# A change to a kernel

A Trainium2 kernel in raw Bass for eight cores. Each change is traced through the code before it is run; then its result is given, and at the end why.

## The inputs

From the reference program:

~~~python
kernel_name = 'mk_macaron_d1_jaxref_r8_2299a0'
~~~

The reference program's inputs, by name, type and shape, before any split over the cores:

~~~text
L0_attn_x: float32 [4, 1024, 128]
L0_attn_Wq: float32 [128, 128]
L0_attn_bq: float32 [128]
L0_attn_Wk: float32 [128, 128]
L0_attn_bk: float32 [128]
L0_attn_Wv: float32 [128, 128]
L0_attn_bv: float32 [128]
L0_attn_Wo: float32 [128, 128]
L0_attn_bo: float32 [128]
L0_ffn_Wg: float32 [128, 8]
L0_ffn_bg: float32 [8]
L0_ffn_W1: float32 [8, 128, 512]
L0_ffn_b1: float32 [8, 512]
L0_ffn_W2: float32 [8, 512, 128]
L0_ffn_b2: float32 [8, 128]
~~~

## The kernel

This version passes the check below. Parts that the changes do not touch are left out, as marked.

~~~python
from contextlib import ExitStack
import numpy as np
import concourse.bass as bass
import concourse.mybir as mybir
F32 = mybir.dt.float32
F32R = mybir.dt.float32r
U32 = mybir.dt.uint32
ALU = mybir.AluOpType
ACT = mybir.ActivationFunctionType
AX = mybir.AxisListType
P = 128
D = 128
B, S = 4, 1024
CORES = 8
CORES_PER_SEQ = CORES // B
OWN = S // CORES_PER_SEQ
TILES = S // P
EPS = 1e-5
E = 8
F = 512
HC = F // P
CH = 512
CT = CH // P
W_RING = 4
H_RING = 2
C_RING = 4
SPLIT_AHEAD = 3
GATE_AT = 1
BIASES = E * HC + E
OWN_FIRST = HC + 1
BUSY_FFN = 4, 12
BUSY_LOGITS, BUSY_HIDDEN = 3, 2
BUSY = {("max", 0, OWN_FIRST): 5, ("turn_xn", 1): 7, ("project", 1): 3, ("turn_max",): 6}
BUSY |= {("max", 0, n): 2 for n in range(13, 16)} | {("max", 1, n): 1 if n % 4 else 3 for n in range(16)}
BUSY_DEN = 13
UNIT = 2
LAG = 2
H, DH = 16, 8
HG = 4
G = H // HG
SLOT = P // HG
ROWS = SLOT // DH
PARTS = ROWS - 1
SUM_ROW = 1
KT = S // P
QT = OWN // P
HALF = 512
PAIR = 2
RING = 7
QUERY, KEY, QUERY_SWAPPED, KEY_SWAPPED, VALUE = range(5)
MATS = 5
ATT_LOADS = 5 + G
SCALE = 1.0 / float(np.sqrt(DH))
C_ID, C_IOTA = 0, P
C_MB2 = P + CT * E
C_SLOT = C_MB2 + 1
C_END = C_SLOT + HG
def wait(eng, sem, n):
    if n > 0:
        eng.wait_ge(sem, n)
def three_pass(pe, out, lhs, rhs, start, stop, passes=range(3)):
    pairs = ((0, 0), (1, 0), (0, 1))
    for n in passes:
        a, b = pairs[n]
        ins = pe.matmul(out, lhs[a], rhs[b], start=start and n == 0, stop=stop and n == len(pairs) - 1)
    return ins
class Scope:
    def __init__(self, nc, ctx, tag):
        self.nc, self.ctx, self.tag = nc, ctx, tag
    def sb(self, name, shape, dt=F32):
        return self.ctx.enter_context(self.nc.sbuf_tensor(f"{self.tag}_{name}", shape, dt))
    def psum(self, name, shape):
        return self.ctx.enter_context(self.nc.psum_tensor(f"{self.tag}_{name}", shape, F32))
    def sem(self, name):
        return self.ctx.enter_context(self.nc.semaphore(f"{self.tag}_{name}"))
class Kept:
    def __init__(self, nc, ctx):
# ... lines 78 to 80 left out
        self.ident = self.cst[:, C_ID:C_ID + P]
# ... lines 82 to 90 left out
        self.xn_t = self.turned[:, 0:2, :]
# ... lines 92 to 103 left out
        self.xn = k.sb("xn", [P, QT, D])
# ... lines 105 to 113 left out
        self.att_w_split = k.sem("att_w_split")
# ... lines 115 to 117 left out
        self.xn_ready = k.sem("xn_ready")
        self.xhi_ready = k.sem("xhi_ready")
# ... lines 120 to 125 left out
        self.own_placed = [k.sem(f"own_placed{j}") for j in range(HG)]
def part(h):
    return slice(h * OWN, (h + 1) * OWN)
def att_statistics(dve, kept, h):
    base = 2 * QT * h
    for t in range(QT):
        at = slice(h * OWN + t * P, h * OWN + (t + 1) * P)
        dve.bn_stats(kept.att_stats[:, t, :], kept.x_all[:, at]).then_inc(kept.ln_step, 1)
    dve.wait_ge(kept.ln_step, base + QT)
    for t in range(QT):
        dve.bn_aggr(kept.att_mean_var[:, t, :], kept.att_stats[:, t, :]).then_inc(kept.ln_step, 1)
    dve.wait_ge(kept.ln_step, base + 2 * QT)
    dve.tensor_scalar(kept.att_var_eps[:, :], kept.att_mean_var[:, :, 1], EPS, None, ALU.add).then_inc(kept.var_ready, 1)
def att_root(pool, kept, h):
    pool.wait_ge(kept.var_ready, h + 1)
    pool.tensor_tensor(kept.att_rstd[:, :], kept.att_var_eps[:, :], kept.half_power[:, :], ALU.pow).then_inc(kept.rstd_ready, 1)
def att_normalise(dve, kept, h):
    dve.wait_ge(kept.rstd_ready, h + 1)
    for t in range(QT):
        at = slice(h * OWN + t * P, h * OWN + (t + 1) * P)
        dve.tensor_scalar(kept.xn[:, t, :], kept.x_all[:, at], kept.att_mean_var[:, t, 0:1],
                          kept.att_rstd[:, t:t + 1], ALU.subtract, ALU.mult).then_inc(kept.xn_ready, 1)
def project(pe, kept, out, m, h):
    if h == 1:
        return pe.matmul(out, kept.att_w_raw[:, m, :], kept.xn_others, start=True, stop=True)
    return three_pass(pe, out, [w[:, m, :] for w in kept.att_w], [kept.xn_t[:, p, part(h)] for p in range(2)], True, True)
def rotate(dve, kept, m, h, made, swapped, filled, read):
    a, b = kept.low[m][:, part(h)].bitcast(F32), kept.raw[m][:, part(h)]
    high = kept.high[m][:, part(h)]
    for table, (out, bank, w) in enumerate(((a, made, m), (b, swapped, m + 2))):
        dve.wait_ge(*filled[table])
        dve.scalar_tensor_tensor(out, bank, kept.b_qk[:, w:w + 1], kept.rope[:, table, part(h)],
                                 ALU.add, ALU.mult).then_inc(read[table][0], 1)
    for sem, n in read:
# ... lines 160 to 163 left out
    dve.wait_ge(kept.sum_ready[m], h + 1)
    dve.tensor_tensor(kept.low[m][:, part(h)], b, high.bitcast(F32), ALU.subtract).then_inc(kept.low_ready[m], 1)
def keep_busy(pe, out, left, right, n):
    for _ in range(n):
        pe.matmul(out, left, right, start=True, stop=True)
def slot_rows(kept, n):
    return kept.cst[:, C_SLOT:C_SLOT + HG].unsqueeze(2).to_broadcast([P, HG, n])
def place_queries(sp, kept, out, g, done):
    rows = slice(g * P // ROWS, (g + 1) * P // ROWS)
    for r, p in enumerate((kept.high, kept.high, kept.low)):
        sp.dma_start(out[r::ROWS, :].bitcast(F32), p[QUERY][rows, :].bitcast(F32)).then_inc(done, 16)
def place_keys(sp, kept, out, g, j, h, done, low_waited=None):
    rows = slice((g * HG + j) * DH, (g * HG + j + 1) * DH)
    for r, p in ((0, kept.high), (2, kept.high), (1, kept.low)):
        if p is kept.low and low_waited is not None:
            sp.wait_ge(*low_waited)
        sp.dma_start(out[j * SLOT + r:(j + 1) * SLOT:ROWS, j, :].bitcast(F32),
                     p[KEY][rows, part(h)].bitcast(F32)).then_inc(done, 16)
def ffn_phase(nc, tag, kept, n_tokens, ffn, first, c_dram, out_dram):
    NCH = n_tokens // CH
    LAST = NCH * E - 1
    x_all, ident, w_hi, w_lo, xn_t = kept.x_all, kept.ident, kept.w_hi, kept.w_lo, kept.xn_t
    iota = kept.cst[:, C_IOTA:C_IOTA + CT * E].rearrange("p (t e) -> p t e", e=E)
    with ExitStack() as ctx:
# ... lines 188 to 194 left out
        y_part = ph.sb("y_part", [P, 2, CH])
        y_sum = ph.sb("y_sum", [P, NCH, CH])
        stats = ph.sb("stats", [P, CT, 6])
        mean_var = ph.sb("mean_var", [P, CT, 2])
        var_eps = ph.sb("var_eps", [P, CT])
        rstd = ph.sb("rstd", [P, CT])
        xn = kept.xn
        xn_whole = ph.sb("xn_whole", [P, CH])
        top = ph.sb("top", [P, CT, 8])
        top_at = ph.sb("top_at", [P, CT, 8], U32)
        top_atf = ph.sb("top_atf", [P, CT, 2])
        shifted = ph.sb("shifted", [P, CT, E + 1])
        e_logit = ph.sb("e_logit", [P, CT, E + 1])
        e_sum = ph.sb("e_sum", [P, CT])
        e_two = ph.sb("e_two", [P, CT])
# ... lines 210 to 218 left out
        y_ps = ph.psum("y_ps", [P, 2, CH])
        t_ps = ph.psum("t_ps", [P, CH])
        g_bank = ph.psum("g_bank", [P, CH])
        def own_bank(n):
            return h_ps[:, n, :] if n < HC else g_bank[:, :]
        g_ps = g_bank[:, 0:CT * E].rearrange("p (t e) -> p t e", e=E)
        loaded = ph.sem("loaded")
        x_first = ph.sem("x_first")
# ... lines 227 to 234 left out
        rstd_ready = ph.sem("rstd_ready")
        xn_ready = ph.sem("xn_ready")
        t_filled = ph.sem("t_filled")
        t_drained = ph.sem("t_drained")
        xhi_ready = ph.sem("xhi_ready")
        xlo_ready = ph.sem("xlo_ready")
        g_filled = ph.sem("g_filled")
        shift_ready = ph.sem("shift_ready")
        logit_read = ph.sem("logit_read")
        swapped_read = ph.sem("swapped_read")
        swapped_filled = ph.sem("swapped_filled")
        exp_ready = ph.sem("exp_ready")
        comb_ready = ph.sem("comb_ready")
        h_filled = ph.sem("h_filled")
# ... lines 249 to 260 left out
        LOADS = 4
        FILLED = 4 * first
        t_uses = [("xn", -1), ("gate", -1)]
        for k in range(NCH):
            more = k + 1 < NCH
            t_uses += [("xn", k)] * more + [("gate", k)] * more + [("y", k)] * more
        t_uses += [("att_xn", NCH), ("att_key", NCH), ("att_query", NCH)] * first + [("y", NCH - 1)]
        def t_use(what, k):
            return t_uses.index((what, k))
        UNITS = HC // UNIT
        def unit(n):
            return slice(n * UNIT, (n + 1) * UNIT)
        def added(i):
            k, e = divmod(i, E)
            return k * (E - 1) + e
        def tokens(k):
            return slice(k * CH, (k + 1) * CH)
        def bodies(body):
            for k in range(NCH):
                body(k, first_chunk=k == 0, last=k == NCH - 1)
        block = ctx.enter_context(nc.Block())
        @block.sync
        def _(sp):
            def store_rows(k):
                sp.wait_ge(t_drained, t_use("gate", k - 1) + 1)
                sp.dma_start(c_dram[k], c_rows[:, :]).then_inc(c_stored, 16)
                sp.wait_ge(c_stored, 16 * (k + 1))
            def widen(i):
                k, e = divmod(i, E)
                if i >= C_RING:
                    sp.wait_ge(y_scaled, i - C_RING + 1)
                sp.dma_start(c_wide[:, i % C_RING, :], c_dram[k][e, :].partition_broadcast(P)).then_inc(c_copied[i % C_RING], 16)
            if first:
# ... lines 294 to 321 left out
                sp.dma_start(kept.att_w_raw, ffn["W"].rearrange("m d n -> d m n")).then_inc(kept.att_loaded, 16)
                for i in range(C_RING, NCH * E):
                    if i % E == 0:
                        store_rows(i // E)
                    widen(i)
                sp.wait_ge(kept.first_filled, 2)
                sp.wait_ge(kept.low_ready[KEY], 1)
                for j in range(HG):
                    if j == -(-OWN_FIRST // QT):
                        sp.wait_ge(kept.low_ready[QUERY], 1)
                        place_queries(sp, kept, kept.first_query, 0, kept.query_placed[0])
                    place_keys(sp, kept, kept.own_keys, 0, j, 0, kept.own_placed[j])
            else:
                store_rows(0)
                for i in range(E):
                    widen(i)
                sp.wait_ge(t_drained, t_use("y", 0) + 1)
                sp.dma_start(out_dram.rearrange("(t p) d -> p t d", p=P),
                             x_all[:, tokens(0)].rearrange("p (t d) -> p t d", d=D)).then_inc(stored, 16)
                sp.wait_ge(stored, 16)
        @block.gpsimd
        def _(pool):
            if first:
                pool.memset(kept.wo[:, :, :], 0.0).then_inc(filled, 1)
                pool.memset(kept.half_power[:, :], -0.5).then_inc(filled, 1)
                pool.memset(kept.e_base[:, :, :], float(np.e)).then_inc(filled, 1)
                pool.memset(kept.ones_row[:, :], 1.0).then_inc(filled, 1)
                pool.memset(kept.first_query[:, :].bitcast(F32), 0.0).then_inc(kept.first_filled, 1)
                pool.wait_ge(filled, FILLED)
            def root(k):
                pool.wait_ge(var_ready, k + 1)
                pool.tensor_tensor(rstd[:, :], var_eps[:, :], kept.half_power[:, :], ALU.pow).then_inc(rstd_ready, 1)
            def exponential(k):
                pool.wait_ge(shift_ready, 2 * (k + 1))
                pool.tensor_tensor(e_logit[:, :, :], kept.e_base[:, :, :], shifted[:, :, :], ALU.pow).then_inc(exp_ready, 1)
            root(0)
            for k in range(1, NCH):
                root(k)
                exponential(k)
            if first:
                att_root(pool, kept, 0)
        @block.vector
        def _(dve):
            steps = [0]
            def step(ins):
                ins.then_inc(dve_step, 1)
                steps[0] += 1
            def settled():
                dve.wait_ge(dve_step, steps[0])
            def layernorm_stats(k):
                for t in range(CT):
                    step(dve.bn_stats(stats[:, t, :], x_all[:, k * CH + t * P:k * CH + (t + 1) * P]))
                settled()
                for t in range(CT):
                    step(dve.bn_aggr(mean_var[:, t, :], stats[:, t, :]))
                settled()
                dve.tensor_scalar(var_eps[:, :], mean_var[:, :, 1], EPS, None, ALU.add).then_inc(var_ready, 1)
            def layernorm_apply(k):
                dve.wait_ge(rstd_ready, k + 1)
                for t in range(CT):
                    dve.tensor_scalar(xn[:, t, :], x_all[:, k * CH + t * P:k * CH + (t + 1) * P], mean_var[:, t, 0:1],
                                      rstd[:, t:t + 1], ALU.subtract, ALU.mult).then_inc(xn_ready, 1)
            def transposed_low(k):
                dve.wait_ge(xhi_ready, k + 1)
                dve.tensor_tensor(xn_t[:, 1, tokens(k)], xn_whole[:, :], xn_t[:, 0, tokens(k)].bitcast(F32),
                                  ALU.subtract).then_inc(xlo_ready, 1)
            def wide(ap, n=E):
                return ap.unsqueeze(2).to_broadcast([P, CT, n])
            def gate_shift(k):
                dve.wait_ge(g_filled, k + 1)
                for t in range(CT):
                    step(dve.max(top[:, t, :], g_ps[:, t, :]))
                settled()
                dve.tensor_tensor(shifted[:, :, 0:E], g_ps[:, :, :], wide(top[:, :, 0]), ALU.subtract).then_inc(shift_ready, 1)
                dve.tensor_tensor(shifted[:, :, E], top[:, :, 1], top[:, :, 0], ALU.subtract).then_inc(shift_ready, 1)
            def gate_places(k):
                for t in range(CT):
                    step(dve.max_index(top_at[:, t, :], top[:, t, :], g_ps[:, t, :]))
                settled()
                dve.tensor_copy(top_atf[:, :, :], top_at[:, :, 0:2]).then_inc(logit_read, 1)
                dve.wait_ge(logit_read, k + 1)
                step(dve.tensor_tensor(hit[:, :, :, :], iota.unsqueeze(2).to_broadcast([P, CT, 2, E]),
                                       top_atf[:, :, :].unsqueeze(3).to_broadcast([P, CT, 2, E]), ALU.is_equal))
            def gate_weights(k):
                dve.wait_ge(exp_ready, k + 1)
                settled()
                step(dve.tensor_reduce(e_sum[:, :], e_logit[:, :, 0:E], AX.X, ALU.add))
                step(dve.tensor_scalar(e_two[:, :], e_logit[:, :, E], 1.0, None, ALU.add))
                step(dve.tensor_tensor(second_part[:, :, :], hit[:, :, 1, :], wide(e_logit[:, :, E]), ALU.mult))
                settled()
                step(dve.scalar_tensor_tensor(denominator[:, :], e_sum[:, :], 1e-8, e_two[:, :], ALU.mult, ALU.add))
                step(dve.tensor_tensor(numerator[:, :, :], hit[:, :, 0, :], second_part[:, :, :], ALU.add))
                settled()
                step(dve.reciprocal(reciprocal[:, :], denominator[:, :]))
                settled()
            def gate_combine(k):
                dve.tensor_tensor(comb[:, :, :], numerator[:, :, :], wide(reciprocal[:, :]), ALU.mult).then_inc(comb_ready, 1)
            def scale_result(i):
                k, e = divmod(i, E)
                dve.wait_ge(c_copied[i % C_RING], 16 * (i // C_RING + 1))
                dve.wait_ge(w2_done, i + 1)
                out = y_sum[:, k, :] if e == 0 else y_part[:, i % 2, :]
                dve.scalar_tensor_tensor(out, y_ps[:, i % 2, :], kept.b_col[:, E * HC + e:E * HC + e + 1],
                                         c_wide[:, i % C_RING, :], ALU.add, ALU.mult).then_inc(y_scaled, 1)
            def sum_result(i):
                k, e = divmod(i, E)
                if e == 0:
                    return
                dve.wait_ge(y_scaled, i + 1)
                wait(dve, y_added, added(i - 1))
                dve.tensor_tensor(y_sum[:, k, :], y_sum[:, k, :], y_part[:, i % 2, :], ALU.add).then_inc(y_added, 1)
            def hidden_low(i, n):
                dve.wait_ge(hi_ready, UNITS * i + (n + 1))
                wait(dve, w2_done, i - 1)
                c = unit(n)
                dve.tensor_tensor(h_lo[:, i % 2, c], h[:, i % H_RING, c], h_hi[:, i % 2, c].bitcast(F32),
                                  ALU.subtract).then_inc(lo_ready, 1)
            def add_result(k):
                n = t_use("y", k)
                dve.wait_ge(t_filled, n + 1)
                dve.tensor_tensor(x_all[:, tokens(k)], x_all[:, tokens(k)], t_ps[:, :], ALU.add).then_inc(t_drained, 1)
            def split(e):
                if e < SPLIT_AHEAD:
                    dve.wait_ge(w_high_act, e + 1)
                else:
                    dve.wait_ge(w_loaded[e % W_RING], 32 * (e // W_RING + 1))
                    dve.tensor_copy(w_hi[:, e, :], w_raw[:, e % W_RING, :]).then_inc(w_high, 1)
                    dve.wait_ge(w_high, e - SPLIT_AHEAD + 1)
                dve.tensor_tensor(w_lo[:, e, :], w_raw[:, e % W_RING, :], w_hi[:, e, :].bitcast(F32),
                                  ALU.subtract).then_inc(w_split, 1)
            if first:
                dve.wait_ge(x_first, 16)
            layernorm_stats(0)
            layernorm_apply(0)
            if first:
                split(0)
            transposed_low(0)
            if first:
                split(1)
            gate_shift(0)
            gate_places(0)
            gate_weights(0)
            gate_combine(0)
            if first:
                split(2)
            def body(k, first_chunk, last):
                for e in range(E):
                    i = k * E + e
                    if i > LAG:
                        scale_result(i - LAG - 1)
                    if not first_chunk and e == LAG:
                        sum_result(i - LAG - 1)
                    if first and last and e == 4:
                        dve.wait_ge(kept.xhi_ready, 1)
                        dve.tensor_tensor(xn_t[:, 1, part(0)], t_ps[:, :], xn_t[:, 0, part(0)].bitcast(F32),
                                          ALU.subtract).then_inc(t_drained, 1)
                    if not last and e == 0:
                        if first:
                            dve.wait_ge(x_rest, 16)
                        layernorm_stats(k + 1)
                    if not last and e == 1:
                        layernorm_apply(k + 1)
                    if not last and e == 2:
                        transposed_low(k + 1)
                    if not last and e == 4:
                        gate_shift(k + 1)
                    for n in range(UNITS):
                        if i > 0:
                            hidden_low(i - 1, n)
                        if n == 0 and i > LAG and not (not first_chunk and e == LAG):
                            sum_result(i - LAG - 1)
                    if not first_chunk and e == 2:
                        add_result(k - 1)
                        if first and last:
                            dve.wait_ge(t_drained, t_use("y", k - 1) + 1)
                            att_statistics(dve, kept, 0)
                    if first and last and e == 3:
                        att_normalise(dve, kept, 0)
                    if first and last and e in (5, 6):
                        m, what = ((KEY, "att_key"), (QUERY, "att_query"))[e - 5]
                        n = t_use(what, NCH) + 1
                        rotate(dve, kept, m, 0, t_ps[:, :], g_bank[:, :], ((t_filled, n), (swapped_filled, e - 4)),
                               ((t_drained, n), (swapped_read, e - 4)))
                    if not last and e == 5:
                        gate_places(k + 1)
                    if not last and e == 6:
                        gate_weights(k + 1)
                        gate_combine(k + 1)
                    if first and first_chunk and e + SPLIT_AHEAD < E:
                        split(e + SPLIT_AHEAD)
                    if first and first_chunk and e + SPLIT_AHEAD == E:
                        dve.tensor_copy(kept.own_keys, slot_rows(kept, OWN)).then_inc(kept.first_filled, 1)
                    if first and not first_chunk and e == 0:
                        dve.wait_ge(kept.att_loaded, 16 * ATT_LOADS)
                        dve.tensor_copy(kept.att_w[0][:, :, :], kept.att_w_raw).then_inc(kept.att_w_split, 1)
                        dve.wait_ge(kept.att_w_split, 1)
                        dve.tensor_tensor(kept.att_w[1][:, :, :], kept.att_w_raw,
                                          kept.att_w[0][:, :, :].bitcast(F32), ALU.subtract).then_inc(kept.att_w_split, 1)
            bodies(body)
            def own_maximum(n):
                j, q = divmod(n, QT)
                dve.wait_ge(own_max_filled, n + 1)
                dve.tensor_reduce(kept.neg_max_part[:, 0, q, j:j + 1], own_bank(n), AX.X, ALU.max,
                                  negate=True).then_inc(own_max_read, 1)
            scale_result(LAST - 2)
            hidden_low(LAST, 0)
            sum_result(LAST - 2)
            hidden_low(LAST, 1)
            scale_result(LAST - 1)
            sum_result(LAST - 1)
            if first:
                for n in range(OWN_FIRST - 1):
                    own_maximum(n)
            scale_result(LAST)
            sum_result(LAST)
            if first:
                own_maximum(OWN_FIRST - 1)
            add_result(NCH - 1)
        @block.scalar
        def _(act):
            def transposed_high(k, n):
                act.wait_ge(t_filled, n + 1)
                wait(act, xlo_ready, k)
                wait(act, g_filled, k)
                act.activation(xn_whole[:, :], t_ps[:, :], ACT.Copy).then_inc(t_drained, 1)
                act.wait_ge(t_drained, n + 1)
                act.activation(xn_t[:, 0, tokens(k)], xn_whole[:, :], ACT.Copy).then_inc(xhi_ready, 1)
            def gate_out(k, n):
                act.wait_ge(t_filled, n + 1)
                wait(act, c_stored, 16 * k)
                act.activation(c_rows[:, :], t_ps[0:E, :], ACT.Copy, scale=0.5).then_inc(t_drained, 1)
            def gelu(k, e, n):
                i = k * E + e
                if i >= H_RING:
                    act.wait_ge(lo_ready, UNITS * (i - H_RING) + n + 1)
                for c in range(n * UNIT, (n + 1) * UNIT):
                    act.wait_ge(h_filled, first + HC * i + (c + 1))
                    act.activation(h[:, i % H_RING, c, :], h_ps[:, c, :], ACT.Gelu_apprx_tanh,
                                   bias=kept.b_col[:, e * HC + c:e * HC + c + 1]).then_inc(gelu_done, 1)
            def hidden_high(i, n):
                act.wait_ge(gelu_done, HC * i + (n + 1) * UNIT)
                wait(act, w2_done, i - 1)
                act.activation(h_hi[:, i % 2, unit(n)], h[:, i % H_RING, unit(n)], ACT.Copy).then_inc(hi_ready, 1)
            def weights_high(e):
                act.wait_ge(w_loaded[e % W_RING], 32)
                act.activation(w_hi[:, e, :], w_raw[:, e, :], ACT.Copy).then_inc(w_high_act, 1)
            if first:
                weights_high(0)
                act.wait_ge(h_filled, 1)
                act.activation(kept.b_col[:, :], h_ps[:, HC - 1, 0:BIASES], ACT.Copy).then_inc(b_ready, 1)
            transposed_high(0, t_use("xn", -1))
            if first:
                weights_high(1)
            act.wait_ge(shift_ready, 2)
            act.activation(e_logit[:, :, :], shifted[:, :, :], ACT.Exp).then_inc(exp_ready, 1)
            if first:
                weights_high(2)
                act.wait_ge(b_ready, 1)
            def body(k, first_chunk, last):
                for e in range(E):
                    i = k * E + e
                    if not last and e == 2:
                        transposed_high(k + 1, t_use("xn", k))
                    if first and last and e == 4:
                        act.wait_ge(t_filled, t_use("att_xn", NCH) + 1)
                        act.activation(xn_t[:, 0, part(0)], t_ps[:, :], ACT.Copy).then_inc(kept.xhi_ready, 1)
                    for n in range(UNITS):
                        gelu(k, e, n)
                        if i > 0:
                            hidden_high(i - 1, n)
                        if first_chunk and (e, n) == (GATE_AT, 0):
                            gate_out(0, t_use("gate", -1))
                        if not last and (e, n) == (E - 1, UNITS - 1):
                            gate_out(k + 1, t_use("gate", k))
            bodies(body)
            for n in range(UNITS):
                hidden_high(LAST, n)
        @block.tensor
        def _(pe):
            def turn(n, ins_of):
                wait(pe, t_drained, n)
                for t in range(CT):
                    ins = ins_of(t)
                ins.then_inc(t_filled, 1)
            def turn_xn(k, n):
                def tile(t):
                    pe.wait_ge(xn_ready, CT * k + t + 1)
                    return pe.transpose(t_ps[:, t * P:(t + 1) * P], xn[:, t, :], ident)
                turn(n, tile)
            def logit_bias(k):
                wait(pe, logit_read, k)
                pe.matmul(g_ps[:, :, :], kept.ones_row[:, :], kept.bg_row[:, :].unsqueeze(1).to_broadcast([1, CT, E]),
                          start=True, stop=False)
            def logits(k, n):
                pe.wait_ge(t_drained, n + 1)
                for t in range(CT):
                    ins = pe.matmul(g_ps[:, t, :], xn_whole[:, t * P:(t + 1) * P], kept.wg[:, :], start=False, stop=t == CT - 1)
                ins.then_inc(g_filled, 1)
            def turn_gate(k, n):
                pe.wait_ge(comb_ready, k + 1)
                turn(n, lambda t: pe.transpose(t_ps[0:E, t * P:(t + 1) * P], comb[:, t, :], ident))
            def turn_result(k):
                pe.wait_ge(y_added, added(k * E + E - 1))
                turn(t_use("y", k), lambda t: pe.transpose(t_ps[:, t * P:(t + 1) * P], y_sum[:, k, t * P:(t + 1) * P], ident))
            def first_product(k, e):
                i = k * E + e
                def block(c, passes):
                    at = slice(c * P, (c + 1) * P)
                    return three_pass(pe, h_ps[:, c, :], [w_hi[:, e, at], w_lo[:, e, at]],
                                      [xn_t[:, p, tokens(k)] for p in range(2)], True, True, passes)
                ahead = range(UNIT if i == 0 else 0)
                for c in ahead:
                    block(c, range(2))
                if i == 0:
                    pe.wait_ge(xlo_ready, 1)
                for c in range(HC):
                    if i > 0:
                        pe.wait_ge(gelu_done, HC * i + (c + 1 - HC))
                    block(c, range(2, 3) if c in ahead else range(3)).then_inc(h_filled, 1)
            def second_product(i):
                e = i % E
                wait(pe, y_scaled, i - 1)
                for c in range(HC):
                    if c % UNIT == 0:
                        pe.wait_ge(lo_ready, UNITS * i + c // UNIT + 1)
                    at = slice(F + c * P, F + (c + 1) * P)
                    ins = three_pass(pe, y_ps[:, i % 2, :], [w_hi[:, e, at], w_lo[:, e, at]],
                                     [h_hi[:, i % 2, c, :], h_lo[:, i % 2, c, :]], c == 0, c == HC - 1)
                ins.then_inc(w2_done, 1)
            if first:
                pe.wait_ge(filled, FILLED)
                keep_busy(pe, h_ps[:, 0, :], kept.wo[:, 0, :], kept.wo[:, :, :].rearrange("p t c -> p (t c)"), BUSY_FFN[0])
                pe.wait_ge(loaded, 16 * LOADS + 16)
                pe.transpose(h_ps[:, HC - 1, 0:BIASES], b_rows[:, :], ident[0:BIASES, 0:BIASES]).then_inc(h_filled, 1)
            logit_bias(0)
            if not first:
                keep_busy(pe, h_ps[:, HC - 1, :], kept.w_hi[:, 0, 0:P], kept.w_hi[:, 0, 0:CH], BUSY_FFN[1])
            turn_xn(0, t_use("xn", -1))
            keep_busy(pe, h_ps[:, 0, :], kept.w_hi[:, 0, 0:P], kept.w_hi[:, 0, 0:CH], 0 if first else BUSY_LOGITS)
            logits(0, t_use("xn", -1))
            keep_busy(pe, h_ps[:, 0, :], kept.w_hi[:, 0, 0:P], kept.w_hi[:, 0, 0:CH], 0 if first else BUSY_HIDDEN)
            if first:
                pe.wait_ge(b_ready, 1)
            pe.wait_ge(xhi_ready, 1)
            def body(k, first_chunk, last):
                for e in range(E):
                    i = k * E + e
                    if first and first_chunk:
                        pe.wait_ge(w_split, e + 1)
                    if not first_chunk and e == 0:
                        pe.wait_ge(xlo_ready, k + 1)
                    first_product(k, e)
                    if first_chunk and e == GATE_AT:
                        turn_gate(0, t_use("gate", -1))
                    if not last and e == E - 1:
                        turn_gate(k + 1, t_use("gate", k))
                    if not first_chunk and e == LAG:
                        turn_result(k - 1)
                    if i >= LAG:
                        second_product(i - LAG)
                    if not last and e == 1:
                        turn_xn(k + 1, t_use("xn", k))
                    if not last and e == 3:
                        logit_bias(k + 1)
                        logits(k + 1, t_use("xn", k))
                    if first and last and e == 3:
                        pe.wait_ge(kept.xn_ready, QT)
                        turn(t_use("att_xn", NCH), lambda t: pe.transpose(t_ps[:, t * P:(t + 1) * P], kept.xn[:, t, :], ident))
                    if first and last and e in (4, 5):
                        m, what = ((KEY, "att_key"), (QUERY, "att_query"))[e - 4]
                        pe.wait_ge(kept.att_w_split, 2)
                        pe.wait_ge(t_drained, t_use(what, NCH))
                        wait(pe, logit_read, NCH)
                        wait(pe, swapped_read, e - 4)
                        project(pe, kept, t_ps[:, :], m, 0).then_inc(t_filled, 1)
                        project(pe, kept, g_bank[:, :], m + 2, 0).then_inc(swapped_filled, 1)
            def own_maximum(n):
                j, q = divmod(n, QT)
                if n == 0:
                    pe.wait_ge(kept.query_placed[0], 16 * PARTS)
                    pe.wait_ge(gelu_done, HC * NCH * E)
                    pe.wait_ge(swapped_read, 2)
                if q == 0:
                    pe.wait_ge(kept.own_placed[j], 16 * PARTS)
                pe.matmul(own_bank(n), kept.first_query[:, q * P:(q + 1) * P], kept.own_keys[:, j, :],
                          start=True, stop=True).then_inc(own_max_filled, 1)
            bodies(body)
            second_product(LAST - 1)
            if first:
                for n in range(OWN_FIRST):
                    own_maximum(n)
            second_product(LAST)
            turn_result(NCH - 1)
def attention_phase(nc, tag, kept):
    x_all, ident = kept.x_all, kept.ident
    with ExitStack() as ctx:
        ph = Scope(nc, ctx, tag)
        BLOCKS = OWN // SLOT
        DEN_STEPS = 4
        query = [kept.first_query, ph.sb("query", [P, OWN], F32R)]
        query_max = ph.sb("query_max", [P, 2, OWN], F32R)
        key_more = ph.sb("key", [P, 4, HG, OWN], F32R)
        keys = [(kept.own_keys, key_more[:, 0]), (key_more[:, 1], key_more[:, 2]), (kept.xn_keys, key_more[:, 3])]
# ... lines 725 to 758 left out
        UNITS = HG * QT * 2
        PAIRS = HG // PAIR
        POS = PAIRS * KT
        EXPS = PAIR * POS
        def unit(u):
            j, rest = divmod(u, 2 * QT)
            return j, rest // 2, rest % 2
        OWN_AFTER = OWN_FIRST + RING - 2
        start = [("max", 0, n) for n in range(OWN_FIRST, OWN_AFTER)] + [("turn_xn", 1)]
        start += [("project", 1), ("swapped", 1), ("value", 0), ("value", 1)] + [("max", 0, n) for n in range(OWN_AFTER, HG * QT)]
        start += [("max", 1, n) for n in range(HG * QT)] + [("turn_max",)]
        start_place = {u: n for n, u in enumerate(start)}
        def bank_of(u):
            return (start_place[u] - len(start)) % RING
        def start_bank(u):
            return ring_ps[:, bank_of(u), :]
        def start_drained(u):
            return pro_drained[bank_of(u)]
        def start_count(u):
            return sum(bank_of(v) == bank_of(u) for v in start[:start_place[u] + 1])
        def placed(t):
            return 16 * PARTS * (1, 2, 4, 6)[t]
        S_RING = RING // 2
        A_RING = RING - S_RING
        SUMS_AT = 1
        DEN_AT = range(2, 2 + DEN_STEPS)
        OUTPUT_AT, LAST_OUTPUT_AT = 9, POS - 1
        TURN_AT = POS - 2
        TURN, OUTPUT = UNITS, UNITS + 1
        a_uses = [[[] for p in range(POS)] for g in range(G)]
        coming = [(t, u) for t in range(1, G) for u in range(UNITS)]
        for g in range(G - 1):
            for p in range(POS):
                at_once = 3 - p % 2 if g == 0 and p < 12 else 2
                if g == G - 2 and not coming:
                    at_once = 0
                a_uses[g][p] = [coming.pop(0) for n in range(at_once)]
            a_uses[g][TURN_AT].append((g + 1, TURN))
            if g > 0:
                a_uses[g][OUTPUT_AT].append((g, OUTPUT))
        assert not coming
        EARLY = 2
        a_order = [use for g in range(G) for p in range(POS) for use in a_uses[g][p]]
        def place(t, u):
            return a_order.index((t, u))
        def a_bank(n):
            return ring_ps[:, n % A_RING, :]
        def s_bank(n):
            return ring_ps[:, A_RING + n % S_RING, :]
        WIDE = RING // PAIR
        def wide_bank(p):
            return ring_ps[:, p % WIDE * PAIR:(p % WIDE + 1) * PAIR, :]
        def out_tile(s, q):
            if s == G - 1:
                return ring_ps[:, q, 0:D]
            bank = a_bank(place(s + 1, OUTPUT)) if s < G - 2 else ring_ps[:, RING - 1, :]
            return bank[:, q * D:(q + 1) * D]
        def wait_output(eng, s):
            if s < G - 2:
                eng.wait_ge(a_filled, place(s + 1, OUTPUT) + 1)
            else:
                eng.wait_ge(out_done, s - (G - 2) + 1)
        block = ctx.enter_context(nc.Block())
        @block.sync
        def _(sp):
            sp.wait_ge(query_filled, 1)
            place_queries(sp, kept, query[1], 1, query_placed[1])
            sp.wait_ge(others_filled, 1)
            sp.wait_ge(kept.high_ready[KEY], 2)
            for j in range(HG):
                place_keys(sp, kept, keys[0][1], 0, j, 1, key_placed[j], (kept.low_ready[KEY], 2))
            sp.wait_ge(key_filled[1], 2)
            both = key_more[:, 1:3]
            for j in range(HG):
                sp.wait_ge(key_placed[j], placed(0))
                rows = slice((HG + j) * DH, (HG + j + 1) * DH)
                for r, p in enumerate((kept.high, kept.low, kept.high)):
                    sp.dma_start(both[j * SLOT + r:(j + 1) * SLOT:ROWS, :, j, :].bitcast(F32),
                                 p[KEY][rows, :].bitcast(F32).rearrange("p (h s) -> p h s", h=2)).then_inc(key_placed[j], 16)
            for g in range(G):
                t = g + 2
# ... lines 840 to 852 left out
        def _(pool):
# ... lines 854 to 861 left out
            def fill(out):
                pool.memset(out.bitcast(F32), 0.0).then_inc(key_zeroed, 1)
            fill(keys[2][1])
            for u in (("project", 1), ("value", 0), ("value", 1)):
                pool.wait_ge(start_drained(u), start_count(u))
            fill(keys[2][0])
# ... lines 868 to 871 left out
            pool.wait_ge(key_filled[2], 2 * HG)
            x = x_all[:, part(0)].rearrange("p (t d) -> p t d", d=D)
            pool.tensor_tensor(x, x, kept.b_o[:, :].unsqueeze(1).to_broadcast([P, QT, D]), ALU.add).then_inc(bo_added, 1)
            for s in range(G - 1):
# ... lines 876 to 878 left out
        def _(dve):
            def start_maximum(h, n):
                u = ("max", h, n)
                j, q = divmod(n, QT)
                dve.wait_ge(pro_filled, start_place[u] + 1)
                dve.tensor_reduce(neg_max_part[:, h, q, j:j + 1], start_bank(u), AX.X, ALU.max,
                                  negate=True).then_inc(start_drained(u), 1)
            def maximum(t, u):
                n = place(t, u)
                if u == 0:
                    dve.wait_ge(max_ready, t)
                dve.wait_ge(a_filled, n + 1)
                j, q, h = unit(u)
                dve.tensor_reduce(neg_max_part[:, h, q, j:j + 1], a_bank(n), AX.X, ALU.max,
                                  negate=True).then_inc(a_drained, 1)
            cols = max_cols[:, :, :].rearrange("p q (j c) -> p q j c", c=SLOT)
            def max_columns(t):
                for out in (neg_max[:, :, :], cols[:, :, :, ROWS - 1].bitcast(F32R)):
                    dve.tensor_tensor(out, neg_max_part[:, 0], neg_max_part[:, 1], ALU.min).then_inc(max_joined, 1)
                dve.wait_ge(max_joined, 2 * (t + 1))
                dve.tensor_tensor(cols[:, :, :, 2 * ROWS - 1], neg_max[:, :, :], cols[:, :, :, ROWS - 1],
                                  ALU.subtract).then_inc(max_ready, 1)
            def queries_with_max(t, bank, drained):
                dve.tensor_tensor(query_max[:, t % 2, :], query[t % 2][:, :].bitcast(F32), bank, ALU.add).then_inc(drained, 1)
            def den(s, n):
# ... lines 904 to 915 left out
                elif n == 3:
                    wait(dve, head_scaled, s)
                    ins = dve.transpose(den_back[:, :], blocks.rearrange("p b c -> p (b c)"))
                ins.then_inc(den_step, 1)
# ... lines 920 to 941 left out
            def add_output(bank, done):
                dve.wait_ge(bo_added, 1)
                dve.tensor_tensor(x_all[:, part(0)], x_all[:, part(0)], bank, ALU.add).then_inc(done, 1)
            for g in range(G):
                for p in range(POS):
# ... lines 947 to 976 left out
        def _(act):
            act.activation(keys[0][1], slot_rows(kept, OWN), ACT.Copy).then_inc(others_filled, 1)
            u = ("turn_xn", 1)
            act.wait_ge(pro_filled, start_place[u] + 1)
            act.activation(kept.xn_others, start_bank(u), ACT.Copy).then_inc(start_drained(u), 1)
            def take_values(h):
                u = ("value", h)
                act.wait_ge(pro_filled, start_place[u] + 1)
                act.wait_ge(value_filled, 2 * (h + 1))
                act.activation(value[:, h * QT:(h + 1) * QT, :, 0::ROWS],
                               start_bank(u).rearrange("p (t h d) -> p t h d", t=QT, h=H), ACT.Copy).then_inc(start_drained(u), 1)
            for h in range(2):
                act.activation(keys[1][h], slot_rows(kept, OWN), ACT.Copy).then_inc(key_filled[1], 1)
            for h in range(2):
                take_values(h)
            def take_sums(s):
                act.wait_ge(o_done, KT * (s + 1))
                if s >= 2:
                    wait_output(act, s - 2)
                act.activation(head_sum[:, s % 2, :], o_ps[:, :], ACT.Copy).then_inc(sum_ready, 1)
            for g in range(G):
                for p in range(POS):
                    k, pair = divmod(p, PAIRS)
                    wait(act, o_done, g * KT + (k - 1))
                    if g < G - 1:
                        for n in range(PAIR):
# ... lines 1003 to 1013 left out
        def _(pe):
            def busy(out, n):
                keep_busy(pe, out, kept.w_hi[:, 0, 0:P], kept.w_hi[:, 0, 0:OWN], n)
            def make(u):
                bank = start_bank(u)
                busy(o_ps[:, :], BUSY.get(u, 0))
                wait(pe, start_drained(u), start_count(u) - 1)
                if u[0] == "value":
                    if u[1] == 1:
# ... lines 1023 to 1031 left out
                elif u[0] == "turn_xn":
                    pe.wait_ge(kept.xn_ready, 2 * QT)
                    for t in range(QT):
                        ins = pe.transpose(bank[:, t * P:(t + 1) * P], kept.xn[:, t, :], ident)
# ... lines 1036 to 1051 left out
            def maximum(t, u):
                n = place(t, u)
                j, q, h = unit(u)
                wait(pe, a_drained, n - A_RING + 1)
                if u == 0:
                    pe.wait_ge(query_placed[t % 2], 16 * PARTS * (t // 2 + 1))
                if (q, h) == (0, 0):
                    pe.wait_ge(key_placed[j], placed(t))
                pe.matmul(a_bank(n), query[t % 2][:, q * P:(q + 1) * P], keys[t % len(keys)][h][:, j, :],
                          start=True, stop=True).then_inc(a_filled, 1)
            def turn_max(t):
                n = place(t, TURN)
                wait(pe, a_drained, n - A_RING + 1)
                pe.wait_ge(max_ready, t + 1)
                for q in range(QT):
                    ins = pe.transpose(a_bank(n)[:, q * P:(q + 1) * P], max_cols[:, q, :], ident)
                ins.then_inc(a_filled, 1)
            def take(g, p, n):
                for t, u in a_uses[g][p][n:n + 1]:
                    if u < UNITS:
                        maximum(t, u)
                    elif u == TURN:
                        turn_max(t)
                    else:
                        output(t - 1)
            def score(g, p, n):
# ... lines 1078 to 1084 left out
                if g < G - 1:
                    wait(pe, exp_done, g * EXPS + i - S_RING + 1)
                    out = s_bank(g * EXPS + i)
                else:
# ... lines 1089 to 1093 left out
            def sums(g, k):
                pe.wait_ge(exp_done, g * EXPS + HG * (k + 1))
                if k == 0:
                    wait(pe, sum_ready, g)
                    if g == 0:
                        for h in range(2):
                            pe.wait_ge(start_drained(("value", h)), start_count(("value", h)))
                for j in range(HG):
                    ins = pe.matmul(o_ps[j * SLOT:(j + 1) * SLOT, :], value[:, k, g * HG + j, :], prob[:, k % 2, j, :],
                                    start=k == 0, stop=k == KT - 1)
                ins.then_inc(o_done, 1)
            def output(s):
                if s < G - 2:
                    pe.wait_ge(a_drained, place(s + 1, OUTPUT) - A_RING + 1)
                for q in range(QT):
                    pe.wait_ge(head_scaled, s + 1 + (q if s == G - 1 else 0))
                    ins = pe.matmul(out_tile(s, q), head_sum[:, s % 2, q * P:(q + 1) * P], kept.wo[:, s, :],
                                    start=True, stop=True)
                    if s == G - 1 or q == QT - 1:
                        ins.then_inc(out_done if s >= G - 2 else a_filled, 1)
# ... lines 1114 to 1138 left out
def program(nc, a, out):
    with ExitStack() as ctx:
        kept = Kept(nc, ctx)
        c_dram = [nc.dram_tensor(f"combine_weights{n}", (E, CH), F32, kind="Internal").ap() for n in range(3)]
        ffn_phase(nc, "ffn1", kept, S, a, True, c_dram[0:2], None)
        attention_phase(nc, "attn", kept)
        ffn_phase(nc, "ffn2", kept, OWN, a, False, c_dram[2:], out)
def constants():
    c = np.zeros((P, C_END), np.float32)
    c[:, C_ID:C_ID + P] = np.eye(P)
    c[:, C_IOTA:C_IOTA + CT * E] = np.tile(np.arange(E), CT)
    c[:, C_MB2] = np.arange(P) // E == 1
    c[:, C_SLOT:C_SLOT + HG] = np.arange(P)[:, None] // SLOT == np.arange(HG)
    return c
def token_order(core):
    return np.roll(np.arange(S), -OWN * (core % CORES_PER_SEQ))
def rotary_table(order):
    freq = 1.0 / 10000.0 ** (np.arange(0, DH, 2) / DH)
    freqs = np.concatenate((freq, freq))[::2]
    angle = order[None, :] * np.repeat(freqs, 2)[:, None]
    sign = np.where(np.arange(DH) % 2, 1, -1)[:, None]
    table = np.stack((np.cos(angle), sign * np.sin(angle)), axis=1)
    return np.tile(table, (H, 1, 1)).reshape(P, 2 * S).astype(np.float32)
def shared_arrays(inputs):
    a = {n: np.ascontiguousarray(inputs["L0_ffn_" + n]) for n in ("Wg", "bg", "W1", "b1", "W2", "b2")}
    swapped = np.arange(D) ^ 1
    q, k, v = (inputs["L0_attn_W" + n] for n in "qkv")
    a["W"] = np.stack((q, k, q[:, swapped], k[:, swapped], v))
    q, k, v = (inputs["L0_attn_b" + n] for n in "qkv")
    a["b_qk"] = np.stack((q, k, q[swapped], k[swapped], v), axis=1)
    a["b_v"] = np.ascontiguousarray(inputs["L0_attn_bv"])
    a["b_o"] = np.ascontiguousarray(inputs["L0_attn_bo"])
    a["Wo"] = np.ascontiguousarray(inputs["L0_attn_Wo"])
    a["constants"] = constants()
    return a
def core_arrays(x, core):
    order = token_order(core)
    return {"x": np.ascontiguousarray(x[core // CORES_PER_SEQ][order]), "rope": rotary_table(order)}
def kernel(**inputs):
# ... lines 1178 to 1183 left out
    args = {n: nc.dram_tensor(f"in_{n}", v.shape, mybir.dt.from_np(v.dtype), kind="ExternalInput").ap()
            for n, v in arrays[0].items()}
    out = nc.dram_tensor("out_0", (OWN, D), F32, kind="ExternalOutput").ap()
# ... lines 1187 to 1190 left out
~~~

## The check

Each version is built for the chip and then run in the instruction-level simulator with its race detector on. The run must end, and the outputs must be finite and agree with the reference within bounds. A version can fail by a data race, a semaphore race, a deadlock, NaN or inf, wrong values, a read of memory that it has not written, or a refusal by the build. The simulator fills memory that was never written with NaN and refuses most reads of bytes that still belong to an earlier tile.

## Change 1, to the kernel above

~~~diff
--- before.py
+++ after.py
@@ -355,6 +355,7 @@
                 pool.wait_ge(shift_ready, 2 * (k + 1))
                 pool.tensor_tensor(e_logit[:, :, :], kept.e_base[:, :, :], shifted[:, :, :], ALU.pow).then_inc(exp_ready, 1)
             root(0)
+            exponential(0)
             for k in range(1, NCH):
                 root(k)
                 exponential(k)
@@ -460,18 +461,16 @@
                 split(1)
             gate_shift(0)
             gate_places(0)
-            gate_weights(0)
-            gate_combine(0)
             if first:
                 split(2)
             def body(k, first_chunk, last):
                 for e in range(E):
                     i = k * E + e
-                    if i > LAG:
+                    if i > LAG + 1:
                         scale_result(i - LAG - 1)
                     if not first_chunk and e == LAG:
                         sum_result(i - LAG - 1)
-                    if first and last and e == 4:
+                    if first and last and e == 5:
                         dve.wait_ge(kept.xhi_ready, 1)
                         dve.tensor_tensor(xn_t[:, 1, part(0)], t_ps[:, :], xn_t[:, 0, part(0)].bitcast(F32),
                                           ALU.subtract).then_inc(t_drained, 1)
@@ -488,8 +487,13 @@
                     for n in range(UNITS):
                         if i > 0:
                             hidden_low(i - 1, n)
-                        if n == 0 and i > LAG and not (not first_chunk and e == LAG):
+                        if n == 0 and i > LAG + 1 and not (not first_chunk and e == LAG):
                             sum_result(i - LAG - 1)
+                    if first_chunk and e == GATE_AT:
+                        gate_weights(0)
+                        gate_combine(0)
+                    if i == LAG + 1:
+                        scale_result(0)
                     if not first_chunk and e == 2:
                         add_result(k - 1)
                         if first and last:
@@ -572,24 +576,22 @@
             transposed_high(0, t_use("xn", -1))
             if first:
                 weights_high(1)
-            act.wait_ge(shift_ready, 2)
-            act.activation(e_logit[:, :, :], shifted[:, :, :], ACT.Exp).then_inc(exp_ready, 1)
-            if first:
-                weights_high(2)
                 act.wait_ge(b_ready, 1)
             def body(k, first_chunk, last):
                 for e in range(E):
                     i = k * E + e
                     if not last and e == 2:
                         transposed_high(k + 1, t_use("xn", k))
-                    if first and last and e == 4:
-                        act.wait_ge(t_filled, t_use("att_xn", NCH) + 1)
-                        act.activation(xn_t[:, 0, part(0)], t_ps[:, :], ACT.Copy).then_inc(kept.xhi_ready, 1)
                     for n in range(UNITS):
                         gelu(k, e, n)
+                        if first and i == 0 and n == 0:
+                            weights_high(2)
+                        if first and last and (e, n) == (4, UNITS - 1):
+                            act.wait_ge(t_filled, t_use("att_xn", NCH) + 1)
+                            act.activation(xn_t[:, 0, part(0)], t_ps[:, :], ACT.Copy).then_inc(kept.xhi_ready, 1)
                         if i > 0:
                             hidden_high(i - 1, n)
-                        if first_chunk and (e, n) == (GATE_AT, 0):
+                        if first_chunk and (e, n) == (GATE_AT + 1, 0):
                             gate_out(0, t_use("gate", -1))
                         if not last and (e, n) == (E - 1, UNITS - 1):
                             gate_out(k + 1, t_use("gate", k))
@@ -671,12 +673,23 @@
                     if not first_chunk and e == 0:
                         pe.wait_ge(xlo_ready, k + 1)
                     first_product(k, e)
-                    if first_chunk and e == GATE_AT:
+                    if first_chunk and e == GATE_AT + 1:
                         turn_gate(0, t_use("gate", -1))
                     if not last and e == E - 1:
                         turn_gate(k + 1, t_use("gate", k))
                     if not first_chunk and e == LAG:
                         turn_result(k - 1)
+                    if first and last and e == 4:
+                        pe.wait_ge(kept.xn_ready, QT)
+                        turn(t_use("att_xn", NCH), lambda t: pe.transpose(t_ps[:, t * P:(t + 1) * P], kept.xn[:, t, :], ident))
+                    if first and last and e in (5, 6):
+                        m, what = ((KEY, "att_key"), (QUERY, "att_query"))[e - 5]
+                        pe.wait_ge(kept.att_w_split, 2)
+                        pe.wait_ge(t_drained, t_use(what, NCH))
+                        wait(pe, logit_read, NCH)
+                        wait(pe, swapped_read, e - 5)
+                        project(pe, kept, t_ps[:, :], m, 0).then_inc(t_filled, 1)
+                        project(pe, kept, g_bank[:, :], m + 2, 0).then_inc(swapped_filled, 1)
                     if i >= LAG:
                         second_product(i - LAG)
                     if not last and e == 1:
@@ -684,17 +697,6 @@
                     if not last and e == 3:
                         logit_bias(k + 1)
                         logits(k + 1, t_use("xn", k))
-                    if first and last and e == 3:
-                        pe.wait_ge(kept.xn_ready, QT)
-                        turn(t_use("att_xn", NCH), lambda t: pe.transpose(t_ps[:, t * P:(t + 1) * P], kept.xn[:, t, :], ident))
-                    if first and last and e in (4, 5):
-                        m, what = ((KEY, "att_key"), (QUERY, "att_query"))[e - 4]
-                        pe.wait_ge(kept.att_w_split, 2)
-                        pe.wait_ge(t_drained, t_use(what, NCH))
-                        wait(pe, logit_read, NCH)
-                        wait(pe, swapped_read, e - 4)
-                        project(pe, kept, t_ps[:, :], m, 0).then_inc(t_filled, 1)
-                        project(pe, kept, g_bank[:, :], m + 2, 0).then_inc(swapped_filled, 1)
             def own_maximum(n):
                 j, q = divmod(n, QT)
                 if n == 0:
~~~

### Trace

1. The diff, in order.
 - Pool: `exponential(0)` is added after `root(0)`. It touches `shifted`, `e_logit`, `exp_ready`.
 - DVE prologue: `gate_weights(0)` and `gate_combine(0)` are removed.
 - DVE body: the general `scale_result`/`sum_result` guards become `i > LAG + 1`; the attention low split moves from e 4 to e 5; `gate_weights(0)`/`gate_combine(0)` are placed at `e == GATE_AT`; `scale_result(0)` goes late at `i == LAG + 1`.
 - ACT prologue: the `Exp` into `e_logit` is removed; `weights_high(2)` moves into the body.
 - ACT body: the attention copy to `xn_t` goes to (4, UNITS - 1); `gate_out(0, ...)` goes from (1, 0) to (2, 0).
 - PE body: `turn_gate(0, ...)` goes from e 1 to e 2; the attention turn and projections go from e 3, 4, 5 to e 4, 5, 6, ahead of `second_product`. These touch `t_ps`, `g_bank`, `t_filled`, `t_drained`.

2. Pool exponential. `exponential(0)` waits `shift_ready` 2, which `gate_shift(0)` gives in the DVE prologue with its two increments. `e_base` and `half_power` are filled by Pool memsets in the first phase, ahead of `pool.wait_ge(filled, FILLED)`. With ACT's `Exp` gone, Pool makes all increments of `exp_ready`: 1 for chunk 0, 2 for chunk 1. Does `gate_shift(1)` overwrite `shifted` while Pool still reads it? It runs at e 4 of chunk 0, after `gate_weights(0)` at e 1 has passed `dve.wait_ge(exp_ready, k + 1)`. That wait closes it. All operands are in SBUF, so the rule in the Trainium skill's PSUM page that GpSimd cannot touch PSUM is not met.

3. Does `root(1)` now sit behind something late? Pool runs `root(0)`, `exponential(0)`, `root(1)`, `exponential(1)`. `layernorm_apply(1)` at e 1 needs `rstd_ready` 2, which needs only `shift_ready` 2 (prologue) and `var_ready` 2 (e 0). No cycle here.

4. ACT `weights_high(2)`. DVE's prologue `split(2)` waits `w_high_act` 3, now made after `gelu(0, 0, 0)`. That gelu waits for `h_filled` of blocks 0 and 1, which PE makes after `w_split` 1 and `xlo_ready` 1. DVE issues `split(0)` and `transposed_low(0)` before `split(2)`. The gate shift ahead of it needs only `g_filled` 1. So this chain runs forward.

5. DVE gate weights at e 1. `hidden_low(0, 0)` and `hidden_low(0, 1)` precede them. They need `hi_ready` 1 and 2, from ACT's `hidden_high(0, n)` issued in i = 1 after `gelu(0, 1, n)`. `gelu(0, 1, n)` needs `h_filled` of expert 1, which PE fills in `first_product(0, 1)`. Then `exp_ready` 1 passes, and `gate_combine(0)` raises `comb_ready` to 1. `numerator` and `reciprocal` are ordered by `settled()`, so the values are in place.

6. The uses of `t_ps` by hand. For the first phase NCH = 1024 / 512 = 2. `t_uses` gives: ("xn", -1) 0, ("gate", -1) 1, ("xn", 0) 2, ("gate", 0) 3, ("y", 0) 4, ("att_xn", 2) 5, ("att_key", 2) 6, ("att_query", 2) 7, ("y", 1) 8. The list is not changed. Each use n waits `t_drained` n and fills to n + 1, so the PE code order must follow the index order. Does it, after `turn_gate(0)` moved?

7. PE, chunk 0. Before the body: `turn_xn(0, 0)` makes `t_filled` 1, and ACT's `transposed_high(0, 0)` makes `t_drained` 1.
 - e 0: `first_product(0, 0)`; nothing on `t_ps`.
 - e 1: `first_product(0, 1)`. The test `e == GATE_AT + 1` is 1 == 2, false, so there is no gate turn. `i >= LAG` is 1 >= 2, false. Then the unchanged `if not last and e == 1:` calls `turn_xn(k + 1, t_use("xn", k))`, that is `turn_xn(1, 2)`. `turn` begins with `wait(pe, t_drained, n)`, n = 2.
 - e 2 would issue `turn_gate(0, 1)`, after that wait.
 So use 2 now stands in front of use 1 on the PE queue. Previously `turn_gate` at e 1 came before `turn_xn` at e 1 in the same iteration.

8. Can another increment lift `t_drained` from 1 to 2? The increments printed in this phase are: `transposed_high` (one per call; its second activation increments `xhi_ready`), `gate_out`, `add_result`, the attention low split, and `rotate` through its `read` list. `gate_out(0, 1)` waits `t_filled` 2, while only `turn_xn(0, 0)` has filled, so `t_filled` is 1. `transposed_high(1, 2)` waits `t_filled` 3. `add_result(0)`, the attention split and `rotate` belong to chunk 1. The left-out SP lines load inputs; an increment of `t_drained` there would contradict its count in the version that passes.

9. The ACT side agrees. At e 2, `transposed_high(1, t_use("xn", 0))` comes first and waits `t_filled` 3. `gate_out(0, ...)` follows at (2, 0), after `gelu(0, 2, 0)`. ACT therefore also has use 2 in front of use 1. Even apart from that order, PE stands at `t_drained` >= 2, and the fill that `gate_out` needs lies behind that wait. The cycle is: PE `turn_xn(1)` waits for `gate_out(0)`, which waits for `turn_gate(0)`, which is later on PE. The Trainium skill's TensorE page allows only LDWEIGHTS to be pulled ahead, with MATMULs in program order, so no reordering lets `turn_gate` past the wait.

10. Remaining places, briefly. `scale_result(0)` and `sum_result(0)`: at i = 3 the late `scale_result(0)` runs; `sum_result(0)` would return at e == 0 anyway. At i = 4, `scale_result(1)` resumes. In chunk 1, PE turns `att_xn` at e 4 after `turn_result(0)` at e 2, then key at 5 and query at 6. DVE splits at e 5 before rotating key in that iteration and query at 6, so indices 5, 6, 7 stay in order. `wait(pe, swapped_read, e - 5)` gives 0 and 1, as before. The second phase has NCH 1, so `turn_xn` in the body is skipped and the conflict does not appear there. None of this is reached first.

11. Weighing. The stall of step 7 depends on no timing: in the first phase every schedule reaches PE's wait for `t_drained` 2 with the only source behind it. No earlier race was found in steps 2 to 5. The forecast is a deadlock in chunk 0 of the first feed-forward phase.

Verdict before the run: it deadlocks (chance of passing: 2 in 100).

### Result

The version deadlocked.

~~~text
DeadlockException: Deadlock detected!
simulate(): machine quiescent with 12 timeline(s) still parked — deadlock:
  Core 0: ACT waits for PE, PE waits for ACT.
  Core 0: ACT is stuck at I-559 (EventSemaphore, just before kernel.py:550): ffn1_t_filled (Sem136) is 1 and must be >= 3. PE I-862 (Matmult, kernel.py:611) would add 1, but comes 4 instructions after I-855, where PE is stuck; 7 more instructions would add to it.
  Core 0: PE is stuck at I-855 (EventSemaphore, just before kernel.py:611): ffn1_t_drained (Sem137) is 1 and must be >= 2. ACT I-560 (Activation, kernel.py:550) would add 1, but comes 1 instruction after I-559, where ACT is stuck; 7 more instructions would add to it.
  Core 0: SP is stuck at I-74 (DMACopy, kernel.py:286): ffn1_t_drained (Sem137) is 1 and must be >= 2. ACT I-560 (Activation, kernel.py:550) would add 1, but comes 1 instruction after I-5
~~~

## Trying a fix

Steps 7 to 9 found it. PE I-855 is `turn_xn(1)`, wanting `ffn1_t_drained` 2 at value 1; ACT I-559 is `transposed_high(1)`, wanting `ffn1_t_filled` 3 at 1. The index order must follow the moved gate turn. The message is cut in SP's line.

~~~diff
--- before.py
+++ after.py
@@ -261,8 +261,8 @@
         LOADS = 4
         FILLED = 4 * first
-        t_uses = [("xn", -1), ("gate", -1)]
+        t_uses = [("xn", -1)] + [("xn", 0)] * (NCH > 1) + [("gate", -1)]
         for k in range(NCH):
             more = k + 1 < NCH
-            t_uses += [("xn", k)] * more + [("gate", k)] * more + [("y", k)] * more
+            t_uses += [("xn", k)] * (more and k > 0) + [("gate", k)] * more + [("y", k)] * more
         t_uses += [("att_xn", NCH), ("att_key", NCH), ("att_query", NCH)] * first + [("y", NCH - 1)]
         def t_use(what, k):
~~~

`turn_xn(1)` now waits for `t_drained` 1 and fills to 2; the gate turn follows with 2 and 3. ACT drains in that order, `logits(1)` waits for 2 and `store_rows(0)` for 3. Indices from 3 upward stay, as does the second phase. The main risk is a fault first reached now: the later `scale_result(0)` or attention turns against left-out SP or `rotate` lines. The printed waits show no cycle, so a pass is likely. Chance of passing: 85 in 100.

The patched version passed the check.

The pass confirms that the new numbering frees PE and ACT and that no second fault shows in the simulator; a chip was not tried. It cures the fault and leaves every moved line of the change where it was. `turn_gate(0, ...)` now waits for `transposed_high(1, ...)` to drain `t_ps`. `NCH > 1` and `k > 0` were not run apart. No other printed place needs the mend.

## Why change 1 failed

The deciding rule comes from the code: `turn` waits `t_drained` n before it fills use n, so PE must issue the uses of `t_ps`, and the draining engines must take them, in the order of `t_uses`. Before the change, the gate turn preceded `turn_xn` within e 1, and `gate_out` at (1, 0) preceded `transposed_high` at e 2.

A chip would hang too: the waits themselves form the cycle, and the Trainium skill's TensorE page lets only LDWEIGHTS move ahead. Not run.

The trace in hindsight. Step 7 decided it, by running PE's e 1 and e 2 by hand; step 9 found the second inversion, on ACT. Renumbering the two uses sets both right at once.

Step 8 rested partly on a guess about left-out SP lines. The message settles it: for `t_drained` it counts I-560 and 7 more instructions, which with the one increment already made gives the nine uses in `t_uses`, so no hidden source exists. The words of step 8 that those lines load inputs are too narrow, though: the printed loop calls only `store_rows(1)`, so the `store_rows(0)` where SP is stuck stands among them.

Whether the moved Pool exponential, gate weights and attention turns of steps 2 to 5 and 10 are sound is answered for the simulator by the patched version, which keeps them all.

To carry over. When a change moves one user of a buffer whose turns are numbered on a shared semaphore, list that buffer's uses on each engine in program order and check that every list still follows the numbering.
